# A change to a kernel

A Trainium2 kernel in raw Bass. Each change is traced through the code before it is run; then its result is given, and at the end why.

## The inputs

From the reference program:

~~~python
kernel_name = 'mk_xattn_seq_d4_seqx_r4_6c9fbd'
~~~

The reference program's inputs, by name, type and shape:

~~~text
x: float32 [16, 128, 512]
ctx_2048: float32 [16, 128, 512]
mask_1x1xSxS2_fc1: float32 [1, 1, 128, 128]
mask_Bx1xSxS2_ff1: float32 [16, 1, 128, 128]
mask_Bx1xSxS2_ff0: float32 [16, 1, 128, 128]
mask_BxS2_ik0: int32 [16, 128]
L0_xattn_ln1_s: float32 [512]
L0_xattn_ln1_b: float32 [512]
L0_xattn_w_qkv: float32 [512, 1536]
L0_xattn_b_qkv: float32 [1536]
L0_xattn_w_ao: float32 [512, 512]
L0_xattn_b_ao: float32 [512]
L0_xattn_ln2_s: float32 [512]
L0_xattn_ln2_b: float32 [512]
L0_xattn_w_q: float32 [512, 512]
L0_xattn_b_q: float32 [512]
L0_xattn_w_kv: float32 [512, 1024]
L0_xattn_b_kv: float32 [1024]
L0_xattn_w_co: float32 [512, 512]
L0_xattn_b_co: float32 [512]
L0_xattn_ln3_s: float32 [512]
L0_xattn_ln3_b: float32 [512]
L0_xattn_w1: float32 [512, 2048]
L0_xattn_b1: float32 [2048]
L0_xattn_w2: float32 [2048, 512]
L0_xattn_b2: float32 [512]
L1_xattn_Wq: float32 [512, 512]
L1_xattn_bq: float32 [512]
L1_xattn_Wk: float32 [512, 128]
L1_xattn_bk: float32 [128]
L1_xattn_Wv: float32 [512, 128]
L1_xattn_bv: float32 [128]
L1_xattn_Wo: float32 [512, 512]
L1_xattn_bo: float32 [512]
L1_xattn_gamma: float32 [512]
L1_xattn_beta: float32 [512]
L2_xattn_ln1_w: float32 [512]
L2_xattn_ln1_b: float32 [512]
L2_xattn_ln2_w: float32 [512]
L2_xattn_ln2_b: float32 [512]
L2_xattn_maa_x: float32 [512]
L2_xattn_maa_w1: float32 [512, 160]
L2_xattn_maa_w2: float32 [5, 32, 512]
L2_xattn_maa_stack: float32 [1, 5, 512]
L2_xattn_time_decay: float32 [512]
L2_xattn_td_w1: float32 [512, 64]
L2_xattn_td_w2: float32 [64, 512]
L2_xattn_u: float32 [32, 16, 1]
L2_xattn_Wr: float32 [512, 512]
L2_xattn_Wk: float32 [512, 512]
L2_xattn_Wv: float32 [512, 512]
L2_xattn_Wg: float32 [512, 512]
L2_xattn_Wo: float32 [512, 512]
L2_xattn_gn_w: float32 [512]
L2_xattn_gn_b: float32 [512]
L2_xattn_ffn_maa_k: float32 [512]
L2_xattn_ffn_maa_r: float32 [512]
L2_xattn_Wfk: float32 [512, 512]
L2_xattn_Wfr: float32 [512, 512]
L2_xattn_Wfv: float32 [512, 512]
L3_xattn_q_w: float32 [512, 512]
L3_xattn_q_b: float32 [512]
L3_xattn_kv_w: float32 [512, 1024]
L3_xattn_kv_b: float32 [1024]
L3_xattn_out_w: float32 [512, 512]
L3_xattn_out_b: float32 [512]
L3_xattn_postnorm_w: float32 [512]
L3_xattn_mlp_w1: float32 [512, 2048]
L3_xattn_mlp_b1: float32 [2048]
L3_xattn_mlp_w2: float32 [2048, 512]
L3_xattn_mlp_b2: float32 [512]
~~~

## The kernel

This version passes the check below. Parts that the changes do not touch are left out, as marked.

~~~python
from contextlib import ExitStack
import numpy as np
import concourse.bass as bass
from concourse import mybir
F32 = mybir.dt.float32
I32 = mybir.dt.int32
ALU = mybir.AluOpType
ACT = mybir.ActivationFunctionType
AX = mybir.AxisListType
B = 16
T = 128
D = 512
C = D // 128
SL = 2
NIT = B // SL
TT = SL * T
# ... lines 17 to 20 left out
NMIX = 5
DD = 64
# ... lines 23 to 35 stand in the diff
        engine.wait_ge(sem, count)
class Ring:
    def __init__(self, name, sem, banks, items):
        assert len(items) % len(banks) == 0
        self.banks, self.items = banks, {item: n for n, item in enumerate(items)}
# ... lines 41 to 45 left out
    def bank(self, item):
        return self.banks[self.index(item)]
    def full_sem(self, item):
        return self.full[self.index(item)]
    def free_sem(self, item):
        return self.free[self.index(item)]
# ... lines 52 to 57 left out
    def uses_with(self, it, item):
        return it * self.per_bank + self.items[item] // len(self.banks) + 1
    def wait_free(self, engine, it, start=None, read=()):
        need = {}
        for item in read:
# ... lines 63 to 65 left out
        for bank, uses in need.items():
# ... lines 67 to 75 left out
        if item in self.ahead:
# ... lines 77 to 82 left out
    def uses_with(self, it, item):
        return self.uses_before(it, item) + 1
# ... lines 85 to 106 left out
def bcast(ap, shape, axis):
    return ap.unsqueeze(axis).to_broadcast(shape)
def sequences(engine, it):
    return [it * SL + k if isinstance(it, int) else engine.snap(it * SL + k) for k in range(SL)]
def row_stats(nc, dve, rows, stats, touched, sems, it, eps, mean_square=False):
# ... lines 112 to 119 left out
    if mean_square:
        nc.vector.tensor_tensor(stats[:, :, 8:9], stats[:, :, 6:7], stats[:, :, 6:7], ALU.mult).then_inc(var_done, 1)
        dve.wait_ge(var_done, it * 2 + 1)
        nc.vector.scalar_tensor_tensor(stats[:, :, 9:10], stats[:, :, 8:9], eps, stats[:, :, 7:8],
                                       ALU.add, ALU.add).then_inc(var_done, 1)
    else:
        nc.vector.tensor_scalar(stats[:, :, 9:10], stats[:, :, 7:8], eps, None, ALU.add).then_inc(var_done, 2)
def rstd_on_pool(nc, pool, stats, rstd, minus_half, var_done, rstd_done, it):
# ... lines 128 to 134 stand in the diff
    NK = 2 * T if latent else T
    KB = NK // 128
    NH = 32 if grouped else 16
    HD = D // NH
    U = 2 * SL if grouped or latent else SL
    UPS = U // SL
    HU = NH // UPS
    DVE_COPIES, ACT_COPIES = (0, 1), (2, 3)
    PARTS = 2
    HP = HU // PARTS
    scale = cfg["scale"]
    Wq, Wk, Wv, Wo = weights
    ident, minus_half = const["ident"], const["minus_half"]
# ... lines 148 to 164 stand in the diff
        def ps(name, shape):
            return stack.enter_context(nc.psum_tensor(f"{kind}_{name}", shape, F32))
        sem = Semaphores(nc, kind, stack)
        x = sb("x", [128, SL, D])
        xres = sb("xres", [128, SL, D])
        xn = sb("xn", [128, SL, D]) if normed else None
# ... lines 171 to 183 stand in the diff
        S = sb("scores", [128, 2, 16, 128])
        negmax = sb("negmax", [128, 2, HU])
        rowsum = sb("rowsum", [128, SL, NH])
# ... lines 187 to 218 stand in the diff
        block = stack.enter_context(nc.Block())
        @block.sync
        def _(sp):
            def load(it, after=None):
# ... lines 223 to 232 left out
                for k in range(SL):
# ... lines 234 to 249 left out
                    else:
                        sp.dma_start(msk[:, k, :], mask[seq[k]]).then_inc(mask_loaded[k], 16)
            def store(it):
                seq = sequences(sp, it)
                for k in range(SL):
                    if grouped:
                        sp.wait_ge(y_done, it * SL + k + 1)
                    else:
# ... lines 258 to 263 stand in the diff
                load(it + 1, after=it)
                store(it)
            store(NIT - 1)
            sp.wait_ge(stored, 16 * B)
        @block.gpsimd
        def _(pool):
            def norm_scale(it):
                rstd_on_pool(nc, pool, stats, rstd, minus_half, norm_sems[2], rstd_done, it)
# ... lines 272 to 280 stand in the diff
                if kind == "self" and isinstance(it, int) and it == 0:
                    const["rows_load"].wait(pool)
                for k in range(SL):
# ... lines 284 to 286 left out
                    elif not isinstance(it, int) or it > 0:
                        pool.wait_ge(pj.free_sem(("out", k)), pj.uses_with(it - 1, ("out", k)))
                    nc.gpsimd.tensor_tensor(xres[:, k, :], x[:, k, :], row(cfg["bo"]), ALU.add)\
                        .then_inc(xres_done, 1)
                if normed:
                    add_bias(it, 0, 0)
                    if not last:
                        norm_scale(it + 1)
                    for part in range(1, PARTS):
# ... lines 296 to 301 stand in the diff
            if grouped:
                norm_scale(NIT - 1)
        @block.scalar
        def _(act):
# ... lines 306 to 310 left out
            def rows_features(it):
                for k in range(SL):
                    act.wait_ge(pj.full_sem(("x", k)), pj.uses_with(it, ("x", k)))
                    nc.scalar.copy(src_t[:, :, k, NK - T:NK],
                                   pj.bank(("x", k))[:, :].rearrange("p (c t) -> p c t", c=C))\
# ... lines 316 to 350 stand in the diff
                    nc.scalar.copy(PT[:, r, :, :], pt.bank((u, r))[:, :].rearrange("p (i t) -> p i t", i=4))\
                        .then_inc(pt.free_sem((u, r)), 1)
            def body(it, last=False):
                for u in range(U - 1):
# ... lines 355 to 362 stand in the diff
                    queries_keys(it + 1, "q")
                if last:
                    copy_probs(it, U - 2)
                exponentials(it, U - 1)
                if not last:
                    queries_keys(it + 1, "k" if normed else "qk")
# ... lines 369 to 377 stand in the diff
            run_iterations(act, body)
        @block.vector
        def _(dve):
# ... lines 381 to 386 stand in the diff
                row_stats(nc, dve, [x[:, k, :] for k in range(SL)], stats, touched, norm_sems, it, cfg["eps"])
            def norm_apply(it):
                dve.wait_ge(rstd_done, it + 1)
                if not isinstance(it, int) or it > 0:
                    dve.wait_ge(pj.full_sem(("x", 1)), pj.uses_with(it - 1, ("x", 1)))
                for k in range(SL):
                    nc.vector.tensor_scalar(xn[:, k, :], x[:, k, :], stats[:, k, 6:7], rstd[:, k, :],
                                            ALU.subtract, ALU.mult).then_inc(xn_done, 1)
            def rows_features(it):
                for k in range(SL):
                    dve.wait_ge(pj.full_sem(("x", k)), pj.uses_with(it, ("x", k)))
                    for c in range(C):
                        last = nc.vector.tensor_scalar(src_t[:, c, k, :], pj.bank(("x", k))[:, c * 128:c * 128 + 128],
# ... lines 400 to 411 stand in the diff
                row_stats(nc, dve, [xres[:, k, :] for k in range(SL)], stats, touched, norm_sems, it, cfg["eps"])
            def output_norm(it):
                dve.wait_ge(rstd_done, it + 1)
                for k in range(SL):
                    nc.vector.tensor_scalar(xres[:, k, :], xres[:, k, :], stats[:, k, 6:7], rstd[:, k, :],
                                            ALU.subtract, ALU.mult).then_inc(y_steps, 1)
                    dve.wait_ge(y_steps, it * 4 + 2 * k + 1)
                    nc.vector.tensor_tensor(xres[:, k, :], xres[:, k, :], row("g_gamma"), ALU.mult)\
# ... lines 420 to 423 left out
            def body(it, last=False):
                if not grouped:
                    for k in range(SL):
                        dve.wait_ge(mask_loaded[k], it * 16 + 16)
                        if latent:
                            wait_count(dve, scores_read, it * U)
                            nc.vector.tensor_scalar(bias[:, k, 0:T], key_mask[:, k, :], 0.0, -3.0e38,
                                                    ALU.is_equal, ALU.mult).then_inc(bias_done, 1)
                        else:
                            wait_count(dve, bias_added, it * U * PARTS)
                            nc.vector.tensor_scalar(bias[:, k, :], msk[:, k, :], 1.0, 10000.0,
                                                    ALU.subtract, ALU.mult).then_inc(bias_done, 1)
                def values(n):
# ... lines 437 to 446 stand in the diff
                    out, src = S[:, u % 2, :, :], sc[:, :, :].rearrange("p r (i t) -> p (r i) t", i=4)
                    if latent:
                        dve.wait_ge(bias_done, it * 2 + k + 1)
                        out = out.rearrange("p (a kb) t -> p a (kb t)", kb=2)
                        src = sc[:, :, :].rearrange("p r (i t) -> p (r i) t", i=2)
                        nc.vector.scalar_tensor_tensor(out, src, scale, bcast(bias[:, k, :], [128, 8, NK], 1),
                                                       ALU.mult, ALU.add).then_inc(scores_read, 1)
# ... lines 454 to 458 left out
                def row_max(u, parts=range(PARTS)):
                    for part in parts:
                        if normed:
# ... lines 462 to 486 stand in the diff
                        copy_probs(u - 1)
                    scale_and_mask(u)
# ... lines 489 to 502 left out
                    else:
# ... lines 504 to 511 left out
                                copy_probs(u - 1)
                        if grouped and u == 1 and not first_of_all:
# ... lines 514 to 520 stand in the diff
                    key_blocks(it + 1)
# ... lines 522 to 527 stand in the diff
                    else:
                        nc.vector.tensor_tensor(o[:, k, :], pj.bank(("out", k))[:, :], xres[:, k, :], ALU.add)\
# ... lines 530 to 541 left out
        def _(pe):
# ... lines 543 to 584 left out
            def body(it, last=False):
                def begin(item):
                    wait_count(pe, pj.free_sem(item), pj.uses_before(it, item))
                def project_values():
                    kv = ctx_sb if kind in ("cross", "group") else src_t
                    for n in range(v_items):
                        begin(("v", n))
                        k, kb = n // KB, n % KB
                        for c in range(C):
                            product = nc.tensor.matmul(pj.bank(("v", n))[:, 0:vw], kv[:, c, k, kb * 128:kb * 128 + 128],
                                                    Wv[:, c, :], start=c == 0, stop=c == C - 1)
                        product.then_inc(pj.full_sem(("v", n)), 1)
                def scores(u):
# ... lines 598 to 611 stand in the diff
                                m = i + (4 // KB) * (u % UPS)
                                product = nc.tensor.matmul(sc[:, r, i * NK:(i + 1) * NK],
                                                        q_t[32 * r:32 * r + 32, m, k * T:k * T + T],
                                                        k_t[32 * r:32 * r + 32, m, k * NK:(k + 1) * NK],
                                                        start=True, stop=True)
# ... lines 617 to 626 stand in the diff
                    pe.wait_ge(pt.free_sem((u, r)), pt.uses_with(it, (u, r)))
                    if r == 0:
                        if u % UPS == 0:
                            begin(("pv", k))
                        if u == 0:
# ... lines 632 to 650 stand in the diff
                    own_weights.wait(pe, 3)
                project_values()
                for u in range(U):
# ... lines 654 to 657 left out
                        transpose_probs(u, 1)
# ... lines 659 to 665 stand in the diff
                        project(it + 1)
# ... lines 667 to 683 stand in the diff
                    product.then_inc(pj.full_sem(("out", k)), 1)
# ... lines 685 to 687 left out
def mlp_phase(nc, cfg, const, x_in, x_out, x_res, weights, own_weights, next_weights):
    name, rms = cfg["name"], cfg["rms"]
    W1, W2 = weights
    ident, minus_half, vec, row = const["ident"], const["minus_half"], const["vec"], const["row"]
    with ExitStack() as stack:
        def sb(n, shape):
            return stack.enter_context(nc.sbuf_tensor(f"{name}_{n}", shape, F32))
        sem = Semaphores(nc, name, stack)
# ... lines 696 to 712 left out
        stored = sem("stored")
# ... lines 714 to 781 left out
            def normalise(it):
                for k in range(SL):
                    dve.wait_ge(x_loaded[k], it * 16 + 16)
                row_stats(nc, dve, [x[:, k, :] for k in range(SL)], stats, touched, norm_sems, it, cfg["eps"],
                          mean_square=rms)
                dve.wait_ge(rstd_done, it + 1)
                for k in range(SL):
                    if not isinstance(it, int) or it > 0:
                        dve.wait_ge(px.full_sem(("x", k)), px.uses_with(it - 1, ("x", k)))
                    if rms:
                        nc.vector.tensor_scalar(xn[:, k, :], x[:, k, :], rstd[:, k, :], None, ALU.mult)\
                            .then_inc(xn_done, 1)
                    else:
                        nc.vector.tensor_scalar(xn[:, k, :], x[:, k, :], stats[:, k, 6:7], rstd[:, k, :],
                                                ALU.subtract, ALU.mult).then_inc(xn_done, 1)
# ... lines 797 to 844 left out
def recurrence_phase(nc, const, x_in, x_out, ctx, state_t, weights, own_weights, next_weights):
    W, maa_w1, maa_w2a, maa_w2b, td_w1, td_w2 = weights
    ident, minus_half, vec, row = const["ident"], const["minus_half"], const["vec"], const["row"]
    MIX_AT = {1: 0, 0: 1, 2: 2, 3: 3, 4: 4}
    JH = HS // 2
    UNITS = [(m, jh) for m in range(C) for jh in range(2)]
    NU = len(UNITS)
    with ExitStack() as stack:
        def sb(n, shape, dt=F32):
            return stack.enter_context(nc.sbuf_tensor(f"rec_{n}", shape, dt))
        def ps(n, shape):
            return stack.enter_context(nc.psum_tensor(f"rec_{n}", shape, F32))
        sem = Semaphores(nc, "rec", stack)
# ... lines 858 to 875 left out
        k_t = sb("k_t", [128, SL, C, T])
# ... lines 877 to 882 left out
        A = sb("A", [128, JH, T])
        S = [sb(f"S{i}", [128, JH, T]) for i in range(2)]
# ... lines 885 to 915 left out
        stored = sem("stored")
# ... lines 917 to 1369 left out
            def begin(ring, s, item, read=()):
                ring.wait_free(pe, s.it, (item, s.k), [(other, s.k) for other in read])
            def done(ring, s, item, last):
                last.then_inc(ring.full_sem((item, s.k)), 1)
            def transpose(ring, s, item, src):
                for c in range(C):
                    last = nc.tensor.transpose(ring.bank((item, s.k))[:, c * 128:c * 128 + 128], src(c), ident)
                done(ring, s, item, last)
# ... lines 1378 to 1552 left out
    def __init__(self, sem, name, pairs, late=()):
        self.loads = [(sem(f"weights_{name}{n}"), dst, src, n in late) for n, (dst, src) in enumerate(pairs)]
    def start(self, engine, late=False):
        for loaded, dst, src, is_late in self.loads:
# ... lines 1557 to 1561 left out
def build(nc, a, out):
    with ExitStack() as stack:
        def sb(name, shape, dt=F32):
            return stack.enter_context(nc.sbuf_tensor(name, shape, dt))
        def sem(name):
            return stack.enter_context(nc.semaphore(name))
        rows_between = [nc.dram_tensor(f"rows_{n}", (B, T, D), F32, kind="Internal").ap() for n in "ABCDEF"]
        offsets, width = {}, 0
# ... lines 1570 to 1572 left out
        vectors = sb("vectors", [128, width])
        rows = sb("rows", [128, len(ROWS), D])
# ... lines 1575 to 1583 stand in the diff
        }
        def view(region, parts):
            at, out = 0, []
# ... lines 1587 to 1596 left out
        A_w = view(region_a, square)
        A_load = WeightLoad(sem, "A", list(zip(A_w, [a[f"A_w{i}"] for i in "qkvo"])), late=range(4))
        C_w, C_load = load("C", region_a, mlp, [a["C_w1"], a["C_w2"]])
# ... lines 1600 to 1602 left out
        E_load = WeightLoad(sem, "E", list(zip(E_w[:10], E_sources)) + [
# ... lines 1604 to 1608 left out
        setup = sem("setup")
        memset_done = sem("memset_done")
# ... lines 1611 to 1639 stand in the diff
            recurrence_phase(nc, const, rD, rE, a["s0"], a["state_t"],
                             (W, E_w[8], maa_w2a, maa_w2b, E_w[9], td_w2), E_load, F_load)
# ... lines 1642 to 1648 stand in the diff
def layout(i):
    g = {k: np.asarray(v) for k, v in i.items()}
    def w(m):
        return m.reshape(-1, 128, m.shape[1]).transpose(1, 0, 2)
    def cols(v):
        return v.reshape(-1, 128).T
    L0, L1, L2, L3 = (f"L{n}_xattn_" for n in range(4))
    qkv, kv = g[L0 + "w_qkv"], g[L0 + "w_kv"]
    bqkv, bkv = g[L0 + "b_qkv"], g[L0 + "b_kv"]
    pkv, pbkv = g[L3 + "kv_w"], g[L3 + "kv_b"]
# ... lines 1659 to 1679 stand in the diff
        "x": g["x"], "ctx_t": ctx.reshape(B, T, C, 128).transpose(0, 3, 2, 1),
        "state_t": ctx[:, 0:2, :].reshape(B, 2, C, 128).transpose(0, 3, 1, 2),
# ... lines 1682 to 1685 left out
        "rows": np.concatenate([row[n] for n in ROWS]).reshape(1, -1),
# ... lines 1687 to 1692 stand in the diff
        "D_wq": w(gq), "D_wk": w(g[L1 + "Wk"]), "D_wv": w(g[L1 + "Wv"]), "D_wo": w(g[L1 + "Wo"]),
        "maa_w1": w(g[L2 + "maa_w1"]), "maa_w2": g[L2 + "maa_w2"].reshape(NMIX * DM, D),
        "td_w1": w(g[L2 + "td_w1"]), "td_w2": g[L2 + "td_w2"],
# ... lines 1696 to 1701 stand in the diff
    return {k: np.ascontiguousarray(v) for k, v in a.items()}
# ... lines 1703 to 1713 left out
~~~

## The check

Each version is built for the chip and then run in the instruction-level simulator with its race detector on. The run must end, and the outputs must be finite and agree with the reference within bounds. A version can fail by a data race, a semaphore race, a deadlock, NaN or inf, wrong values, a read of memory that it has not written, or a refusal by the build. The simulator fills memory that was never written with NaN and refuses most reads of bytes that still belong to an earlier tile.

## Change 1, to the kernel above

~~~diff
--- before.py
+++ after.py
@@ -23,13 +23,13 @@
 HS = 16
 NHR = D // HS
 HPT = 128 // HS
-VECTORS = [("ln1_s", 4), ("ln1_b", 4), ("b_q0", 4), ("b_k0", 4), ("b_v0", 4),
-           ("ln2_s", 4), ("ln2_b", 4), ("b_q1", 4), ("b_k1", 4), ("b_v1", 4),
+VECTORS = [("ln1_s", 4), ("ln1_b", 4), ("b_q0", 4), ("b_k0", 4),
+           ("ln2_s", 4), ("ln2_b", 4), ("b_q1", 4), ("b_k1", 4),
            ("ln3_s", 4), ("ln3_b", 4), ("b1", 16),
-           ("g_bq", 4), ("g_bk", 1), ("g_bv", 4),
+           ("g_bq", 4), ("g_bk", 1),
            ("r_ln1_w", 4), ("r_ln1_b", 4), ("r_ln2_w", 4), ("r_ln2_b", 4), ("maa_x", 4),
            ("maa_stack", 20), ("time_decay", 4), ("u", 4), ("ffn_k", 4), ("ffn_r", 4),
-           ("p_bq", 4), ("p_bk", 4), ("p_bv", 4), ("p_norm", 4), ("p_b1", 16)]
+           ("p_bq", 4), ("p_bk", 4), ("p_norm", 4), ("p_b1", 16)]
 ROWS = ["b_ao", "b_co", "b2", "g_bo", "g_gamma", "g_beta", "gn_w", "gn_b", "p_bo", "p_b2"]
 def wait_count(engine, sem, count):
     if not isinstance(count, int) or count > 0:
@@ -128,7 +128,7 @@
     pool.wait_ge(var_done, it * 2 + 2)
     nc.gpsimd.tensor_tensor(rstd[:, :, 0:1], stats[:, :, 9:10], minus_half[:, 0:SL].unsqueeze(2), ALU.pow)\
         .then_inc(rstd_done, 1)
-def attention_phase(nc, cfg, const, x_in, x_out, ctx_t, mask, weights, own_weights, next_weights):
+def attention_phase(nc, cfg, const, x_in, x_out, ctx_t, mask, value_bias, weights, own_weights, next_weights):
     kind = cfg["kind"]
     normed = kind in ("self", "cross")
     grouped, latent = kind == "group", kind == "latent"
@@ -148,17 +148,15 @@
     vec, row = const["vec"], const["row"]
     def early_transposes(u):
         return latent or grouped and u > 0
-    def blocks(u):
-        out = []
-        for r in range(4):
-            for i in range(4):
-                if grouped:
-                    out.append(((4 * (r % 2) + i) * 4 + 2 * (u % 2) + r // 2, 0))
-                elif latent:
-                    out.append((4 * (2 * (u % 2) + i // 2) + r, i % 2))
-                else:
-                    out.append((4 * i + r, 0))
-        return out
+    def slots(b):
+        return [4 * r + b for r in range(4)]
+    def head_slots(j):
+        first = 4 * (j % 4) + KB * (j // 4)
+        return slice(first, first + KB)
+    def sum_column(u, j):
+        if grouped:
+            return (2 * (u % 2) + j // 8) * 8 + 2 * (j % 4) + j // 4 % 2
+        return 8 * (u % UPS) + j if latent else j
     with ExitStack() as stack:
         def sb(name, shape, dt=F32):
             return stack.enter_context(nc.sbuf_tensor(f"{kind}_{name}", shape, dt))
@@ -171,13 +169,14 @@
         stats = sb("stats", [128, SL, 10])
         rstd = sb("rstd", [128, SL, 1])
         touched = sb("touched", [128, 1])
+        v_bias = sb("v_bias", [128, D])
         src_t = sb("src_t", [128, C, SL, NK])
         ctx_sb = sb("ctx_t", [128, C, SL, T]) if kind in ("cross", "group") else None
         q_t = sb("q_t", [128, C, TT])
-        k_t = sb("k_t", [128, 1 if grouped else C, SL * NK])
-        k_diag = sb("k_diag", [128, SL, 8, T]) if grouped else None
+        k_t = sb("k_t", [128, C, SL * NK]) if not grouped else None
+        k_pair = sb("k_pair", [128, SL, 2, T]) if grouped else None
         vw = 128 if grouped else D
-        v = sb("v", [128, SL, KB, vw])
+        v = sb("v", [128, SL, KB, 256 if grouped else D])
         msk = sb("mask", [128, SL, NK]) if not latent else None
         bias = sb("bias", [128, SL, NK]) if not grouped else None
         key_mask = sb("key_mask", [128, SL, T], I32) if latent else None
@@ -187,32 +186,37 @@
         rinv = sb("rinv", [128, SL, NH])
         PT = sb("probs_t", [128, 4, 4, 128])
         o = sb("o", [128, SL, D])
+        ri = sb("ri", [128, D])
+        rinv_by_feature = sb("rinv_by_feature", [128, SL, D])
         o_t = sb("o_t", [128, SL, C, T])
         sc = ps("sc", [128, 4, BANK])
         pj_banks = [ps(f"pj{i}", [128, BANK]) for i in range(2)]
         pt_banks = [ps(f"pt{i}", [128, BANK]) for i in range(2)]
         k_items = v_items = 4 if latent else 2
-        early_ot = [("pv", 0), ("ot", 0)] if U == 4 else []
+        early_ot = [("pv", 0), ("ri", 0)] if U == 4 else []
         pj = AheadRing("pj", sem, pj_banks, before=[("v", n) for n in range(v_items)] + early_ot,
                        ahead=[("x", 0), ("x", 1), ("q", 0), ("q", 1)] + [("k", n) for n in range(k_items)],
-                       after=[(w, k) for w in ("pv", "ot", "out") for k in range(SL) if (w, k) not in early_ot])
+                       after=[item for item in [("pv", 0), ("ri", 0), ("pv", 1), ("ri", 1), ("out", 0), ("out", 1)]
+                              if item not in early_ot])
         pt = Ring("pt", sem, pt_banks, [(u, r) for u in range(U) for r in range(4)])
         x_loaded = [sem(f"x_loaded{k}") for k in range(SL)]
         ctx_loaded = [sem(f"ctx_loaded{k}") for k in range(SL)]
         mask_loaded = [sem(f"mask_loaded{k}") for k in range(SL)]
         stored = sem("stored")
+        v_bias_loaded = sem("v_bias_loaded")
         norm_sems = (sem("stat_done"), sem("aggr_done"), sem("var_done"))
         rstd_done = sem("rstd_done")
         xn_done = sem("xn_done")
         xres_done = sem("xres_done")
         bias_done = sem("bias_done")
-        diag_done = sem("diag_done")
+        padded = sem("padded")
         scores_ready = sem("scores_ready")
         scores_read = sem("scores_read")
         bias_added = sem("bias_added")
         max_done = sem("max_done")
         exp_done = sem("exp_done")
         rinv_done = sem("rinv_done")
+        rinv_spread = sem("rinv_spread")
         y_steps = sem("y_steps")
         y_done = sem("y_done")
         stack.callback(sem.clear)
@@ -258,6 +262,7 @@
                         sp.wait_ge(pj.free_sem(("out", k)), pj.uses_with(it, ("out", k)))
                     sp.dma_start(x_out[seq[k]], o[:, k, :]).then_inc(stored, 16)
             load(0)
+            sp.dma_start(v_bias[:, :], value_bias.to_broadcast([128, D])).then_inc(v_bias_loaded, 16)
             load(1, after=0)
             store(0)
             with sp.Fori(1, NIT - 1) as it:
@@ -272,9 +277,15 @@
             def add_bias(it, u, part):
                 pool.wait_ge(bias_done, it * 2 + u + 1)
                 pool.wait_ge(scores_read, it * U + u + 1)
-                at = slice(part * HP, (part + 1) * HP)
-                nc.gpsimd.tensor_tensor(S[:, u, at, :], S[:, u, at, :], bcast(bias[:, u, :], [128, HP, T], 1),
+                half = S[:, u, :, :].rearrange("p (r h) t -> p r h t", r=4)[:, :, 2 * part:2 * part + 2, :]
+                nc.gpsimd.tensor_tensor(half, half,
+                                        bias[:, u, :].unsqueeze(1).unsqueeze(1).to_broadcast([128, 4, 2, T]),
                                         ALU.add).then_inc(bias_added, 1)
+            def spread_inverse(it, k):
+                pool.wait_ge(rinv_done, it * 2 + k + 1)
+                by_head = bcast(rinv[:, k, :], [128, NH, HD], 2)
+                nc.gpsimd.tensor_tensor(rinv_by_feature[:, k, :].rearrange("p (h d) -> p h d", h=NH),
+                                        by_head, bcast(const["ones"][:, 0:NH], [128, NH, HD], 2), ALU.mult).then_inc(rinv_spread, 1)
             def body(it, last=False):
                 if grouped and not (isinstance(it, int) and it == 0):
                     norm_scale(it - 1)
@@ -296,6 +307,8 @@
                         add_bias(it, 0, part)
                     for part in range(PARTS):
                         add_bias(it, 1, part)
+                for k in range(SL):
+                    spread_inverse(it, k)
             if normed:
                 norm_scale(0)
             run_iterations(pool, body)
@@ -316,35 +329,27 @@
                         .then_inc(pj.free_sem(("x", k)), 1)
             def queries_keys(it, part=("q", "k")):
                 for w, n_items, bias_name in (("q", 2, cfg["bq"]), ("k", k_items, cfg["bk"])):
-                    for n in range(n_items if w in part else 0):
+                    for n in range(n_items if w in part and not (w == "k" and grouped) else 0):
                         act.wait_ge(pj.full_sem((w, n)), pj.uses_with(it, (w, n)))
                         bank = pj.bank((w, n))
-                        if w == "k" and grouped:
-                            last = nc.scalar.activation(k_t[:, 0, n * T:(n + 1) * T], bank[:, 0:T],
-                                                        ACT.Identity, bias=vec(bias_name, 0))
-                        else:
-                            per = 1 if w == "k" and latent else 2
-                            width = TT if w == "q" else SL * NK
-                            dst = q_t if w == "q" else k_t
-                            for i in range(per):
-                                last = nc.scalar.activation(dst[:, n * per + i, :], bank[:, i * width:(i + 1) * width],
-                                                            ACT.Identity, bias=vec(bias_name, n * per + i))
+                        per = 1 if w == "k" and latent else 2
+                        width = TT if w == "q" else SL * NK
+                        dst = q_t if w == "q" else k_t
+                        for i in range(per):
+                            last = nc.scalar.activation(dst[:, n * per + i, :], bank[:, i * width:(i + 1) * width],
+                                                        ACT.Identity, bias=vec(bias_name, n * per + i))
                         last.then_inc(pj.free_sem((w, n)), 1)
             def exponentials(it, u):
                 if u % UPS == 0:
                     wait_count(act, rinv_done, it * 2)
-                for j, h in enumerate([h for h, kb in blocks(u) if kb == 0]):
+                for j in range(HU):
                     if j % HP == 0:
                         act.wait_ge(max_done, (it * U + u) * PARTS + j // HP + 1)
-                    nc.scalar.activation(S[:, u % 2, j * KB:(j + 1) * KB, :], S[:, u % 2, j * KB:(j + 1) * KB, :],
-                                         ACT.Exp, bias=negmax[:, u % 2, j:j + 1],
-                                         accum_out=rowsum[:, u // UPS, h:h + 1]).then_inc(exp_done, 1)
-            def output_features(it, k):
-                act.wait_ge(pj.full_sem(("ot", k)), pj.uses_with(it, ("ot", k)))
-                for c in range(C):
-                    last = nc.scalar.activation(o_t[:, k, c, :], pj.bank(("ot", k))[:, c * 128:c * 128 + 128],
-                                                ACT.Identity, bias=vec(cfg["bv"], c))
-                last.then_inc(pj.free_sem(("ot", k)), 1)
+                    at = head_slots(j)
+                    nc.scalar.activation(S[:, u % 2, at, :], S[:, u % 2, at, :],
+                                         ACT.Exp, bias=negmax[:, u % 2, at.start // KB:at.start // KB + 1],
+                                         accum_out=rowsum[:, u // UPS, sum_column(u, j):sum_column(u, j) + 1])\
+                        .then_inc(exp_done, 1)
             def copy_probs(it, u):
                 for r in ACT_COPIES:
                     act.wait_ge(pt.full_sem((u, r)), pt.uses_with(it, (u, r)))
@@ -355,8 +360,6 @@
                     if not normed and u > 0:
                         copy_probs(it, u - 1)
                     exponentials(it, u)
-                if early_ot:
-                    output_features(it, 0)
                 if not normed and not last:
                     rows_features(it + 1)
                 if normed and not last:
@@ -369,9 +372,6 @@
                 if not last:
                     copy_probs(it, U - 2)
                 copy_probs(it, U - 1)
-                if not early_ot:
-                    output_features(it, 0)
-                output_features(it, 1)
             if not normed:
                 rows_features(0)
             queries_keys(0)
@@ -381,6 +381,10 @@
             if latent:
                 nc.vector.memset(bias[:, :, T:NK], 0.0).then_inc(y_steps, 1)
                 dve.wait_ge(y_steps, 1)
+            if grouped:
+                nc.vector.memset(v[:, :, :, :], 0.0).then_inc(padded, 1)
+                dve.wait_ge(padded, 1)
+            dve.wait_ge(v_bias_loaded, 16)
             def norm_stats(it):
                 for k in range(SL):
                     dve.wait_ge(x_loaded[k], it * 16 + 16)
@@ -400,12 +404,14 @@
                                                        vec(cfg["ln_s"], c), vec(cfg["ln_b"], c), ALU.mult, ALU.add)
                     last.then_inc(pj.free_sem(("x", k)), 1)
             def key_blocks(it):
-                for k in range(SL):
-                    dve.wait_ge(pj.free_sem(("k", k)), pj.uses_with(it, ("k", k)))
-                    wait_count(dve, scores_ready, it * U)
-                    nc.vector.tensor_tensor(k_diag[:, k, :, :], bcast(k_t[:, 0, k * T:k * T + T], [128, 8, T], 1),
-                                            bcast(const["head_mask"], [128, 8, T], 2), ALU.mult)\
-                        .then_inc(diag_done, 1)
+                wait_count(dve, scores_ready, it * U)
+                for k in range(SL):
+                    dve.wait_ge(pj.full_sem(("k", k)), pj.uses_with(it, ("k", k)))
+                    for i in range(2):
+                        last = nc.vector.tensor_scalar(k_pair[:, k, i, :], pj.bank(("k", k))[:, 0:T],
+                                                       vec(cfg["bk"], 0), const["parity"][:, i:i + 1],
+                                                       ALU.add, ALU.mult)
+                    last.then_inc(pj.free_sem(("k", k)), 1)
             def output_stats(it):
                 for k in range(SL):
                     dve.wait_ge(pj.free_sem(("out", k)), pj.uses_with(it, ("out", k)))
@@ -437,10 +443,16 @@
                     dve.wait_ge(pj.full_sem(("v", n)), pj.uses_with(it, ("v", n)))
                     bank = pj.bank(("v", n))
                     if grouped:
-                        dst, src = v[:, n, 0, :], bank[:, 0:128]
+                        for i in range(2):
+                            pairs = "p (a i d) -> p a i d"
+                            last = nc.vector.tensor_tensor(
+                                v[:, n, 0, :].rearrange(pairs, i=2, d=32)[:, :, i, 16 * i:16 * i + 16],
+                                bank[:, 0:128].rearrange(pairs, i=2, d=16)[:, :, i, :],
+                                v_bias[:, 0:128].rearrange(pairs, i=2, d=16)[:, :, i, :], ALU.add)
+                        last.then_inc(pj.free_sem(("v", n)), 1)
                     else:
-                        dst, src = v[:, n // KB, n % KB, :], bank[:, :]
-                    nc.vector.tensor_copy(dst, src).then_inc(pj.free_sem(("v", n)), 1)
+                        nc.vector.tensor_tensor(v[:, n // KB, n % KB, :], bank[:, :], v_bias[:, :], ALU.add)\
+                            .then_inc(pj.free_sem(("v", n)), 1)
                 def scale_and_mask(u):
                     k = u // UPS
                     dve.wait_ge(scores_ready, it * U + u + 1)
@@ -462,25 +474,26 @@
                             dve.wait_ge(bias_added, (it * U + u) * PARTS + part + 1)
                         else:
                             dve.wait_ge(scores_read, it * U + u + 1)
-                        nc.vector.tensor_reduce(out=negmax[:, u % 2, part * HP:(part + 1) * HP],
-                                                in_=S[:, u % 2, part * HP * KB:(part + 1) * HP * KB, :]
-                                                .rearrange("p (h b) t -> p h (b t)", b=KB),
+                        heads = slice(part * HP // 4, (part + 1) * HP // 4)
+                        nc.vector.tensor_reduce(out=negmax[:, u % 2, :].rearrange("p (r h) -> p r h", r=4)[:, :, heads],
+                                                in_=S[:, u % 2, :, :].rearrange("p (r h b) t -> p r h (b t)", r=4, b=KB)
+                                                [:, :, heads, :],
                                                 op=ALU.max, axis=AX.X, negate=True).then_inc(max_done, 1)
                 def copy_probs(u):
                     for r in DVE_COPIES:
                         dve.wait_ge(pt.full_sem((u, r)), pt.uses_with(it, (u, r)))
                         nc.vector.tensor_copy(PT[:, r, :, :], pt.bank((u, r))[:, :].rearrange("p (i t) -> p i t", i=4))\
                             .then_inc(pt.free_sem((u, r)), 1)
-                def normalise(k):
+                def invert_sums(k):
                     dve.wait_ge(exp_done, it * U * HU + (k + 1) * UPS * HU)
                     nc.vector.reciprocal(rinv[:, k, :], rowsum[:, k, :]).then_inc(rinv_done, 1)
-                    dve.wait_ge(rinv_done, it * 2 + k + 1)
+                def normalise(k):
+                    dve.wait_ge(pj.full_sem(("ri", k)), pj.uses_with(it, ("ri", k)))
+                    nc.vector.tensor_copy(ri[:, :], pj.bank(("ri", k))[:, :]).then_inc(pj.free_sem(("ri", k)), 1)
+                    dve.wait_ge(pj.free_sem(("ri", k)), pj.uses_with(it, ("ri", k)))
                     dve.wait_ge(pj.full_sem(("pv", k)), pj.uses_with(it, ("pv", k)))
-                    wait_count(dve, stored, it * 32)
-                    nc.vector.tensor_tensor(o[:, k, :].rearrange("p (h d) -> p h d", h=NH),
-                                            pj.bank(("pv", k))[:, :].rearrange("p (h d) -> p h d", h=NH),
-                                            bcast(rinv[:, k, :], [128, NH, HD], 2), ALU.mult)\
-                        .then_inc(pj.free_sem(("pv", k)), 1)
+                    nc.vector.tensor_tensor(o_t[:, k, :, :].rearrange("p c t -> p (c t)"), pj.bank(("pv", k))[:, :],
+                                            ri[:, :], ALU.mult).then_inc(pj.free_sem(("pv", k)), 1)
                 first_of_all = isinstance(it, int) and it == 0
                 for u in range(U):
                     if u > 0 and early_transposes(u - 1):
@@ -514,7 +527,9 @@
                             output_stats(it - 1)
                             output_norm(it - 1)
                         if u % UPS == 0:
+                            invert_sums(u // UPS - 1)
                             normalise(u // UPS - 1)
+                invert_sums(SL - 1)
                 copy_probs(U - 1)
                 normalise(SL - 1)
                 if grouped and not last:
@@ -522,6 +537,8 @@
                 for k in range(SL):
                     dve.wait_ge(pj.full_sem(("out", k)), pj.uses_with(it, ("out", k)))
                     dve.wait_ge(xres_done, it * 2 + k + 1)
+                    if not grouped:
+                        wait_count(dve, stored, it * 32)
                     if grouped:
                         nc.vector.tensor_tensor(xres[:, k, :], pj.bank(("out", k))[:, :], xres[:, k, :], ALU.add)\
                             .then_inc(pj.free_sem(("out", k)), 1)
@@ -598,14 +615,13 @@
                     k = u // UPS
                     for item in pj.latest([("q", 0), ("q", 1)] + [("k", i) for i in range(k_items)]):
                         pe.wait_ge(pj.free_sem(item), pj.uses_with(it, item))
-                    if grouped:
-                        pe.wait_ge(diag_done, it * 2 + k + 1)
                     wait_count(pe, scores_read, it * U + u)
                     if grouped:
-                        for r in range(4):
-                            j, half = 2 * (u % 2) + r // 2, r % 2
-                            product = nc.tensor.matmul(sc[:, r, :], q_t[:, j, k * T:k * T + T],
-                                                    k_diag[:, k, 4 * half:4 * half + 4, :], start=True, stop=True)
+                        for i in range(2):
+                            for r in range(4):
+                                product = nc.tensor.matmul(sc[:, r, i * 256:(i + 1) * 256],
+                                                           q_t[32 * r:32 * r + 32, 2 * (u % 2) + i, k * T:k * T + T],
+                                                           k_pair[32 * r:32 * r + 32, k, :, :], start=True, stop=True)
                     else:
                         for i in range(4 // KB):
                             for r in range(4):
@@ -617,10 +633,10 @@
                     product.then_inc(scores_ready, 1)
                 def transpose_probs(u, r):
                     wait_count(pe, pt.free_sem((u, r)), pt.uses_before(it, (u, r)))
-                    pe.wait_ge(exp_done, it * U * HU + u * HU + (r + 1) * HU // 4)
-                    for i in range(4):
+                    pe.wait_ge(exp_done, it * U * HU + u * HU + (4 * (r // 2 + 1) if latent else 4 * (r + 1)))
+                    for i, slot in enumerate(slots(r)):
                         product = nc.tensor.transpose(pt.bank((u, r))[:, i * 128:i * 128 + 128],
-                                                   S[:, u % 2, 4 * r + i, :], ident)
+                                                   S[:, u % 2, slot, :], ident)
                     product.then_inc(pt.full_sem((u, r)), 1)
                 def weigh_values(u, r):
                     k = u // UPS
@@ -632,19 +648,23 @@
                             for item in pj.latest([("v", n) for n in range(v_items)]):
                                 if pj.index(item) != pj.index(("pv", 0)):
                                     pe.wait_ge(pj.free_sem(item), pj.uses_with(it, item))
-                    for i, (h, kb) in enumerate(blocks(u)[4 * r:4 * r + 4]):
-                        f = (h // 4) * HD if grouped else h * HD
-                        product = nc.tensor.matmul(pj.bank(("pv", k))[:, h * HD:(h + 1) * HD], PT[:, r, i, :],
-                                                v[:, k, kb, f:f + HD], start=kb == 0, stop=kb == KB - 1)
+                    first = not (grouped or latent) or r % 2 == 0
+                    final = not (grouped or latent) or r % 2 == 1
+                    chunk = r if normed else 2 * (u % 2) + r // 2
+                    for i in range(4):
+                        f = (2 * i + r % 2) * 32 if grouped else (4 * chunk + i) * 32
+                        product = nc.tensor.matmul(
+                            pj.bank(("pv", k))[32 * i:32 * i + 32, chunk * 128:chunk * 128 + 128],
+                            v[:, k, r % 2 if latent else 0, f:f + 32], PT[:, r, i, :], start=first, stop=final)
                     if u % UPS == UPS - 1 and r == 3:
                         product.then_inc(pj.full_sem(("pv", k)), 1)
-                def transpose_output(k):
-                    begin(("ot", k))
-                    pe.wait_ge(pj.free_sem(("pv", k)), pj.uses_with(it, ("pv", k)))
+                def spread_sums(k):
+                    begin(("ri", k))
+                    pe.wait_ge(rinv_spread, it * 2 + k + 1)
                     for c in range(C):
-                        product = nc.tensor.transpose(pj.bank(("ot", k))[:, c * 128:c * 128 + 128],
-                                                   o[:, k, c * 128:c * 128 + 128], ident)
-                    product.then_inc(pj.full_sem(("ot", k)), 1)
+                        product = nc.tensor.transpose(pj.bank(("ri", k))[:, c * 128:c * 128 + 128],
+                                                      rinv_by_feature[:, k, c * 128:c * 128 + 128], ident)
+                    product.then_inc(pj.full_sem(("ri", k)), 1)
                 scores(0)
                 if isinstance(it, int) and it == 0:
                     own_weights.wait(pe, 2)
@@ -659,7 +679,7 @@
                     if u + 1 < U:
                         scores(u + 1)
                     if u + 2 == U and early_ot:
-                        transpose_output(0)
+                        spread_sums(0)
                         if not last:
                             transpose_rows(it + 1)
                     if u + 2 == U and not last:
@@ -667,17 +687,17 @@
                     if not early_transposes(u):
                         transpose_probs(u, 0)
                         transpose_probs(u, 1)
+                    if normed and u == 1:
+                        spread_sums(0)
                     for r in (2, 3):
                         weigh_values(u, r - 2)
                         transpose_probs(u, r)
                     weigh_values(u, 2)
                     weigh_values(u, 3)
-                if not early_ot:
-                    transpose_output(0)
-                transpose_output(1)
+                spread_sums(1)
                 for k in range(SL):
                     begin(("out", k))
-                    pe.wait_ge(pj.free_sem(("ot", k)), pj.uses_with(it, ("ot", k)))
+                    pe.wait_ge(pj.free_sem(("pv", k)), pj.uses_with(it, ("pv", k)))
                     for c in range(C):
                         product = nc.tensor.matmul(pj.bank(("out", k))[:, :], o_t[:, k, c, :], Wo[:, c, :],
                                                 start=c == 0, stop=c == C - 1)
@@ -1575,9 +1595,11 @@
         ident = sb("ident", [128, 128])
         head_mask = sb("head_mask", [128, HPT])
         minus_half = sb("minus_half", [128, NHR])
+        parity = sb("parity", [128, 2])
+        ones = sb("ones", [128, NHR])
         region_a = sb("region_a", [128, 8 * C * D + C * (NMIX * DM + DD) + 3 * D])
         const = {
-            "ident": ident[:, :], "minus_half": minus_half, "head_mask": head_mask[:, :],
+            "ident": ident[:, :], "minus_half": minus_half, "head_mask": head_mask[:, :], "parity": parity, "ones": ones,
             "vec": lambda name, c: vectors[:, offsets[name] + c:offsets[name] + c + 1],
             "row": lambda name: rows[:, ROWS.index(name), :],
             "sel_dram": a["sel"],
@@ -1611,29 +1633,31 @@
         with nc.Block() as block:
             @block.sync
             def _(sp):
-                pairs = [(vectors[:, :], a["vectors"]), (ident[:, :], a["ident"]), (head_mask[:, :], a["head_mask"])]
+                pairs = [(vectors[:, :], a["vectors"]), (ident[:, :], a["ident"]), (head_mask[:, :], a["head_mask"]),
+                         (parity[:, :], a["parity"])]
                 for dst, src in pairs:
                     sp.dma_start(dst, src).then_inc(setup, 16)
                 sp.wait_ge(setup, 16 * len(pairs))
             @block.gpsimd
             def _(pool):
                 nc.gpsimd.memset(minus_half[:, :], -0.5).then_inc(memset_done, 1)
+                nc.gpsimd.memset(ones[:, :], 1.0).then_inc(memset_done, 1)
         SELF = dict(kind="self", scale=32 ** -0.5, eps=1e-5, ln_s="ln1_s", ln_b="ln1_b", bq="b_q0", bk="b_k0",
-                    bv="b_v0", bo="b_ao")
+                    bo="b_ao")
         CROSS = dict(kind="cross", scale=32 ** -0.5, eps=1e-5, ln_s="ln2_s", ln_b="ln2_b", bq="b_q1", bk="b_k1",
-                     bv="b_v1", bo="b_co")
-        GROUP = dict(kind="group", scale=16 ** -0.5, eps=1e-6, bq="g_bq", bk="g_bk", bv="g_bv", bo="g_bo")
-        LATENT = dict(kind="latent", scale=1.0 / 32, bq="p_bq", bk="p_bk", bv="p_bv", bo="p_bo")
+                     bo="b_co")
+        GROUP = dict(kind="group", scale=16 ** -0.5, eps=1e-6, bq="g_bq", bk="g_bk", bo="g_bo")
+        LATENT = dict(kind="latent", scale=1.0 / 32, bq="p_bq", bk="p_bk", bo="p_bo")
         ctx_t = a["ctx_t"]
         rA, rB, rC, rD, rE, rF = rows_between
         with nc.sbuf_tensor("region_b", [128, 4 * C * D], F32) as region_b:
             B_w, B_load = load("B", region_b, square, [a[f"B_w{i}"] for i in "qkvo"])
             D_w, D_load = load("D", region_b, [(C, D), (C, 128), (C, 128), (C, D)], [a[f"D_w{i}"] for i in "qkvo"])
-            attention_phase(nc, SELF, const, a["x"], rA, ctx_t, a["mask_self"], A_w, A_load, B_load)
-            attention_phase(nc, CROSS, const, rA, rB, ctx_t, a["mask_cross"], B_w, B_load, C_load)
+            attention_phase(nc, SELF, const, a["x"], rA, ctx_t, a["mask_self"], a["bv_self"], A_w, A_load, B_load)
+            attention_phase(nc, CROSS, const, rA, rB, ctx_t, a["mask_cross"], a["bv_cross"], B_w, B_load, C_load)
             mlp_phase(nc, dict(name="mlp", rms=False, eps=1e-5, ln_s="ln3_s", ln_b="ln3_b", b1="b1", b2="b2"),
                       const, rB, rC, None, C_w, C_load, D_load)
-            attention_phase(nc, GROUP, const, rC, rD, ctx_t, a["mask_group"], D_w, D_load, E_load)
+            attention_phase(nc, GROUP, const, rC, rD, ctx_t, a["mask_group"], a["bv_group"], D_w, D_load, E_load)
         with nc.sbuf_tensor("F_query_key", [128, 2 * C * D], F32) as F_query_key:
             F_w, F_load = load("F", F_query_key, square[:2], [a["F_wq"], a["F_wk"]])
             W = dict(zip(rec_names, E_w))
@@ -1642,7 +1666,7 @@
             with nc.sbuf_tensor("F_value_out", [128, 2 * C * D], F32) as F_value_out:
                 late_w = view(F_value_out, square[2:])
                 F_load.loads += WeightLoad(sem, "F_late", list(zip(late_w, [a["F_wv"], a["F_wo"]])), late=(0, 1)).loads
-                attention_phase(nc, LATENT, const, rE, rF, ctx_t, a["key_mask"], F_w + late_w, F_load,
+                attention_phase(nc, LATENT, const, rE, rF, ctx_t, a["key_mask"], a["bv_latent"], F_w + late_w, F_load,
                                 G_load)
         mlp_phase(nc, dict(name="pmlp", rms=True, eps=1e-6, ln_s="p_norm", b1="p_b1", b2="p_b2"),
                   const, rF, out, rE, G_w, G_load, None)
@@ -1659,21 +1683,22 @@
     ctx = g["ctx_2048"]
     gq = g[L1 + "Wq"].reshape(D, 8, 4, 16).transpose(0, 2, 1, 3).reshape(D, D)
     gbq = g[L1 + "bq"].reshape(8, 4, 16).transpose(1, 0, 2).reshape(D)
-    gbv = np.broadcast_to(g[L1 + "bv"].reshape(8, 1, 16), (8, 4, 16)).reshape(D)
+    gbv = np.pad(g[L1 + "bv"], (0, D - 128))
     vec = {
-        "ln1_s": g[L0 + "ln1_s"], "ln1_b": g[L0 + "ln1_b"], "b_q0": bqkv[:D], "b_k0": bqkv[D:2 * D], "b_v0": bqkv[2 * D:],
-        "ln2_s": g[L0 + "ln2_s"], "ln2_b": g[L0 + "ln2_b"], "b_q1": g[L0 + "b_q"], "b_k1": bkv[:D], "b_v1": bkv[D:],
+        "ln1_s": g[L0 + "ln1_s"], "ln1_b": g[L0 + "ln1_b"], "b_q0": bqkv[:D], "b_k0": bqkv[D:2 * D],
+        "ln2_s": g[L0 + "ln2_s"], "ln2_b": g[L0 + "ln2_b"], "b_q1": g[L0 + "b_q"], "b_k1": bkv[:D],
         "ln3_s": g[L0 + "ln3_s"], "ln3_b": g[L0 + "ln3_b"], "b1": g[L0 + "b1"],
-        "g_bq": gbq, "g_bk": g[L1 + "bk"], "g_bv": gbv,
+        "g_bq": gbq, "g_bk": g[L1 + "bk"],
         "r_ln1_w": g[L2 + "ln1_w"], "r_ln1_b": g[L2 + "ln1_b"], "r_ln2_w": g[L2 + "ln2_w"], "r_ln2_b": g[L2 + "ln2_b"],
         "maa_x": g[L2 + "maa_x"], "maa_stack": g[L2 + "maa_stack"].reshape(-1), "time_decay": g[L2 + "time_decay"],
         "u": g[L2 + "u"].reshape(-1), "ffn_k": g[L2 + "ffn_maa_k"], "ffn_r": g[L2 + "ffn_maa_r"],
-        "p_bq": g[L3 + "q_b"], "p_bk": pbkv[0::2], "p_bv": pbkv[1::2], "p_norm": g[L3 + "postnorm_w"],
+        "p_bq": g[L3 + "q_b"], "p_bk": pbkv[0::2], "p_norm": g[L3 + "postnorm_w"],
         "p_b1": g[L3 + "mlp_b1"],
     }
     row = {"b_ao": g[L0 + "b_ao"], "b_co": g[L0 + "b_co"], "b2": g[L0 + "b2"], "g_bo": g[L1 + "bo"],
            "g_gamma": g[L1 + "gamma"], "g_beta": g[L1 + "beta"], "gn_w": g[L2 + "gn_w"], "gn_b": g[L2 + "gn_b"],
            "p_bo": g[L3 + "out_b"], "p_b2": g[L3 + "mlp_b2"]}
+    bv = {"self": bqkv[2 * D:], "cross": bkv[D:], "group": gbv, "latent": pbkv[1::2]}
     p = np.arange(128)
     sel = (p[:, None, None] == (p[None, None, :] // HS) * HS + np.arange(HS)[None, :, None]).astype(np.float32)
     a = {
@@ -1687,6 +1712,7 @@
         "ident": np.eye(128, dtype=np.float32),
         "head_mask": (p[:, None] // HS == np.arange(HPT)[None, :]).astype(np.float32),
         "sel": sel.reshape(128, HS * 128),
+        "parity": (p[:, None] // HS % 2 == np.arange(2)[None, :]).astype(np.float32),
         "A_wq": w(qkv[:, :D]), "A_wk": w(qkv[:, D:2 * D]), "A_wv": w(qkv[:, 2 * D:]), "A_wo": w(g[L0 + "w_ao"]),
         "B_wq": w(g[L0 + "w_q"]), "B_wk": w(kv[:, :D]), "B_wv": w(kv[:, D:]), "B_wo": w(g[L0 + "w_co"]),
         "C_w1": w(g[L0 + "w1"]), "C_w2": w(g[L0 + "w2"]),
@@ -1696,6 +1722,8 @@
         "F_wq": w(g[L3 + "q_w"]), "F_wk": w(pkv[:, 0::2]), "F_wv": w(pkv[:, 1::2]), "F_wo": w(g[L3 + "out_w"]),
         "G_w1": w(g[L3 + "mlp_w1"]), "G_w2": w(g[L3 + "mlp_w2"]),
     }
+    for kind, bias in bv.items():
+        a["bv_" + kind] = bias.reshape(1, D)
     for name, key in (("k", "Wk"), ("v", "Wv"), ("r", "Wr"), ("g", "Wg"), ("o", "Wo"),
                       ("fk", "Wfk"), ("fr", "Wfr"), ("fv", "Wfv")):
         a["E_w" + name] = w(g[L2 + key].T)
~~~

### Trace

1. Hunks in order.
- `VECTORS` loses the value-bias columns.
- `attention_phase` takes `value_bias`.
- `blocks` gives way to `slots`, `head_slots` and `sum_column`.
- New SBUF: `v_bias`, `k_pair`, `ri`, `rinv_by_feature`; `v` is 256 wide when grouped; `k_diag` goes.
- The `pj` ring has `ri` in place of `ot`, in the order pv0, ri0, pv1, ri1, out0, out1.
- Semaphores: `v_bias_loaded`, `padded` and `rinv_spread` are new; `diag_done` goes.
- SP loads `v_bias`. Pool's `add_bias` takes strided halves, and Pool gains `spread_inverse`.
- ACT: grouped keys and `output_features` go, and `exponentials` is reindexed.
- DVE: `padded` memset, `key_blocks` from PSUM, value bias add, `row_max` slices, `invert_sums`, `normalise` into `o_t`.
- PE: grouped scores, `transpose_probs`, transposed `weigh_values`, `spread_sums`.
- Setup adds `parity` and `ones`. `layout` drops the `b_v` vectors and adds `bv_*` and `parity`.

2. Do the parts of `row_max` match the exponentials? Normed: HU=16, HP=8, KB=1. `head_slots(j)` gives 0,4,8,12,1,5,9,13 for j=0..7. Part 0 takes `heads = slice(0, 2)` of each group of four, so slots 4r and 4r+1, which are the same eight. Latent: HP=4, KB=2. j=0..3 covers slots 0-1, 4-5, 8-9, 12-13, and negmax columns 0,2,4,6, which `slice(0, 1)` of (r=4, h=2) writes. Both agree, and `add_bias` covers the same halves.

3. Are the transposes late enough? Normed `slots(r)` needs j=4r..4r+3, and the wait is `4 * (r + 1)`. Latent r=0,1 need j=0..3 and r=2,3 need j=4..7; the waits are 4,4,8,8. Enough.

4. Normed data path. Slot 4r+i holds head 4i+r, since q and k rows 32r of chunk i are used. `slots(b)` gathers heads 4b..4b+3, and `weigh_values` uses f=(4b+i)*32 and writes partitions 32i of chunk b, which is feature order. `sum_column` gives j, and slot 4(j%4)+j//4 holds head j. The latent case gives chunk 2(u%2)+r//2 and key block r%2, with column 8(u%2)+j; also consistent.

5. Accumulation flags. The Trainium skill's PSUM page says a first matmul clears the bank's bits on the quadrants written. Grouped and latent start at even r and add at odd r on the same chunk, with no other start in that quadrant between them. Completed chunks keep their data. No partial sum is lost.

6. Ring and deadlock. Normed banks: pv0 in 0, ri0 in 1, pv1 in 0, ri1 in 1, out0 in 0, out1 in 1. At u=1 PE runs `transpose_probs(1,0)`, `(1,1)`, then `spread_sums(0)`, which waits for `rinv_spread` it*2+1. Pool gives it after `rinv_done`, which DVE gives before it enters `normalise(0)`. Those two transposes need part 0 of `row_max(1)`. In a middle trip pv0 cannot finish until ACT's `copy_probs(it, 0)`, which follows `exponentials(it, 1)`, so the passing code must already do `row_max(1)` before `normalise(0)`. With U=4, the place of `row_max(2)` and of the early transposes lies in omitted lines; that stays undecided.

7. Overwrites. Pool rewrites `rinv_by_feature[:, k]` after the next `rinv_done`. DVE issues that increment after `normalise(k)` waited for ri full, hence after PE read the buffer. The same chain covers `rinv`. `o_t` is rewritten after DVE waited for `out` full of the preceding iteration. `ri` is written and then awaited through `pj.free_sem(("ri", k))` before its read. These are ordered.

8. Added first reads. `v_bias` is read after `dve.wait_ge(v_bias_loaded, 16)`. The zero gaps in grouped `v` come from the memset, awaited with `padded`. `k_pair` is read by PE after the `k` free wait and rewritten after `scores_ready` reaches (it+1)*4. `parity` is DMAed and `setup` awaits 64. Pool operands are all SBUF, and each DVE instruction has at most one PSUM tensor.

9. Grouped scores. `gq` reorders query columns (8,4,16) to (4,8,16): chunk g, partition 16*kv+d. `sc[:, r, i * 256...]` uses chunk g=2(u%2)+i and `k_pair` halves for kv=2r and 2r+1. So slot 4r+b holds g=2(u%2)+b//2, kv=2r+b%2. The scores are right.

10. Grouped values. `PT[:, b, i]` is kv=2i+b%2, and f=(2i+b%2)*32 selects the padded value block whose 16 live columns sit at 16*(kv%2). The output lands in chunk g at partitions 32i+16*(kv%2)+d = 16*kv+d. `sum_column` gives g*8+kv, so `ri` scales the same order. `o_t[16*kv+d, k, g, :]` is thus in order (g, kv, d).

11. Which order does the output projection expect? Before the change `blocks` gave h=(4*(r%2)+i)*4+2*(u%2)+r//2 = kv*4+g, and `o` was filled at h*16, in order (kv, g, d). The old `gbv` as (8,4,16) confirms it. That order met `"D_wo": w(g[L1 + "Wo"])`, where `w` puts row c*128+p at [p, c]. After the change the projection is still `o_t[:, k, c, :], Wo[:, c, :]`, and the `D_wo` line stands in no hunk.

12. With numbers: kv=1, g=0, d=0 sits at chunk 0, partition 16, and multiplies Wo row 16. Its own row is (1*4+0)*16 = 64. Row 16 belongs to kv=0, g=1. Only features whose two orders coincide meet their own row. Could a load permute it? D_w is built from `[a[f"D_w{i}"] for i in "qkvo"]` through `(dst, src)` pairs, and the `view` has the plain shape (C, D). The query permutation applies to `gq` and `gbq` alone. Nothing printed undoes the new order.

13. Does something hide it? The result gets the residual `xres`, then normalisation with `g_gamma`; a wrong linear mix survives this, for all tokens, and goes on to recurrence and latent phases. The numbers stay finite.

14. Weighing. Certain on every schedule is the grouped output projection with its weight rows in another order than `o_t`. Possible only are a U=4 ordering cycle in omitted lines, and a space refusal whose total cannot be formed. The waits traced for new buffers hold. The forecast is finite wrong values from the group attention onward.

Verdict before the run: it gives wrong values (chance of passing: 4 in 100).

### Result

The version deadlocked.

~~~text
DeadlockException: Deadlock detected!
simulate(): machine quiescent with 29 timeline(s) still parked — deadlock:
  core 0 I-3787: parked on SemWait { wait: SyncWait { sync_type: semaphore, id: 163, ant_name: Some("group_y_done"), wait_mode: sem_ge_imm, wait_value: Some(1), wait_reg: None }, receive_overhead_ns: 0 }
  core 0 I-3894: parked on SemWait { wait: SyncWait { sync_type: semaphore, id: 243, ant_name: Some("group_var_done"), wait_mode: sem_ge_reg, wait_value: None, wait_reg: Some("Pool_tmp_3891") }, receive_overhead_ns: 35 }
  core 0 I-4047: parked on SemWait { wait: SyncWait { sync_type: semaphore, id: 229, ant_name: Some("group_pt_full0"), wait_mode: sem_ge_imm, wait_value: Some(6), wait_reg: None }, receive_overhead_ns: 8 }
  core 0 I-4368: parked on SemWait { wait: SyncWait { sync_type: semaphore, id: 229, ant_name: Some("group_pt_full0"), wait_mode: sem_ge_imm, wait_value: Some(7), wait_reg: None }, receive_overhead_ns: 7 }
[cut]
~~~

## Trying a fix

The cut message parks one wait at `group_pt_full0` 6, item (2,2), and one at 7, item (3,0), which DVE's `copy_probs(U - 1)` awaits in iteration 0. PE has projected (k,0) and (k,1) for iteration 1; `weigh_values(2, 0)` calls `begin(("pv", 1))`, on (k,0)'s bank. Change 1 moved that bank's release from ACT to DVE's `key_blocks(it + 1)`, but left the call behind `copy_probs(U - 1)`, which needs PE transposes from behind `begin`: a cycle. The release must come after the last `row_max` but before that copy; `scores(3)` already precedes the projection. Moving the one call supplies this and keeps the direct PSUM evacuation. Steps 11 and 12 found a second fault, hidden here: `D_wo` must take (g, kv, d) row order.

~~~diff
--- before.py
+++ after.py
@@ -531,8 +531,8 @@
                             normalise(u // UPS - 1)
                 invert_sums(SL - 1)
+                if grouped and not last:
+                    key_blocks(it + 1)
                 copy_probs(U - 1)
                 normalise(SL - 1)
-                if grouped and not last:
-                    key_blocks(it + 1)
                 for k in range(SL):
                     dve.wait_ge(pj.full_sem(("out", k)), pj.uses_with(it, ("out", k)))
@@ -1717,5 +1717,6 @@
         "B_wq": w(g[L0 + "w_q"]), "B_wk": w(kv[:, :D]), "B_wv": w(kv[:, D:]), "B_wo": w(g[L0 + "w_co"]),
         "C_w1": w(g[L0 + "w1"]), "C_w2": w(g[L0 + "w2"]),
-        "D_wq": w(gq), "D_wk": w(g[L1 + "Wk"]), "D_wv": w(g[L1 + "Wv"]), "D_wo": w(g[L1 + "Wo"]),
+        "D_wq": w(gq), "D_wk": w(g[L1 + "Wk"]), "D_wv": w(g[L1 + "Wv"]),
+        "D_wo": w(g[L1 + "Wo"].reshape(8, 4, 16, D).transpose(1, 0, 2, 3).reshape(D, D)),
         "maa_w1": w(g[L2 + "maa_w1"]), "maa_w2": g[L2 + "maa_w2"].reshape(NMIX * DM, D),
         "td_w1": w(g[L2 + "td_w1"]), "td_w2": g[L2 + "td_w2"],
~~~

DVE now frees both key banks before it waits for the last unit's transposes, and `scores_ready` still guards `k_pair`. ACT frees the query banks after `exponentials(it, 3)`, which needs nothing later on DVE. The permuted output weights match `o_t`. No count or space total changes. The remaining risk is the latent phase, whose DVE order rests partly on left-out lines, and a race the deadlock hid; both seem less likely than a pass. Chance of passing: 80 in 100.

The patched version failed with a data race.

~~~text
RaceCondition: Single-core race (core 0)
WRITE(group_o) without proper synchronization with prior op READ(group_o) that updates group_stored to 208, but this WRITE only waited on group_stored >= 192. The prior op is SDMA packets on HWDGE queue of SP (qSPDynamicHW) engines 0,1,2,3,4,5,6,7,8,9,10,11,12,13,14,15 (#211 on engine 0).
Prior Instruction I-3858 :  SP DMACopy out=[dt.float32@rows_D_set:R[SP_tmp_3856][[512, 128], [1, 512]], R64[SP_bcreg1_lo:SP_bcreg1_hi]] in=[dt.float32@group_o_set:[[1024, 128], [1, 512]], R64[SP_bcreg1_lo:SP_bcreg1_hi]] queue=qSPDynamicHW mode=Copy oob_is_err=True cce_op=AluOpType.bypass single_packet=False ant_dge_precooked=True  update:S[group_stored]+=16
[cut]
~~~

### A second try, on top of the first

The first fault is gone: the group phase now gets as far as its thirteenth store, and a race shows that the deadlock hid. The cut message says the DMA that brings `group_stored` to 208 reads `group_o`, while a later write has waited only for 192. As 208 is 13 * 16, the reader is iteration 6's store of k=0; iteration 7's result needs 7 * 32 = 224. The writer is likely `output_norm`'s last step in left-out lines. Change 1 dropped `wait_count(dve, stored, it * 32)` from `normalise` and restored it before the output additions only under `if not grouped:`. There the grouped result goes to `xres`, but `output_norm(it)` later reuses `o`. Waiting for every kind before the additions covers it, with the former count.

~~~diff
--- before.py
+++ after.py
@@ -538,6 +538,5 @@
                     dve.wait_ge(pj.full_sem(("out", k)), pj.uses_with(it, ("out", k)))
                     dve.wait_ge(xres_done, it * 2 + k + 1)
-                    if not grouped:
-                        wait_count(dve, stored, it * 32)
+                    wait_count(dve, stored, it * 32)
                     if grouped:
                         nc.vector.tensor_tensor(xres[:, k, :], pj.bank(("out", k))[:, :], xres[:, k, :], ALU.add)\
~~~

DVE now waits in iteration `it` for both stores of every earlier iteration before `output_norm(it)` can write `o`. Those stores need only `output_norm(it - 1)`, already run at u == 1, so no cycle appears; later increments depend on a later `y_done`, hence come after the wait. The risk left is the latent phase or a value fault not yet reached, since the run stopped in the group phase. Chance of passing: 82 in 100.

The patched version passed the check.

The run confirms the moved call and the restored wait, and bears out the group and latent phases in the simulator; the patched version was not run on a chip. No run tested the `D_wo` hunk alone. The patch cures the faults. The try placed the late writer of `o` by a guess at left-out lines. "Those stores need only `output_norm(it - 1)`" is false: SP also runs `load(it, after=it - 1)` before the last of them. The body of iteration `it` needs that load anyway, so this adds no cycle. The grouped additions into `xres` now also wait for stores of `o`, an order they do not need themselves; by the code a wait at the start of `output_norm(it)` would serve.

## Why change 1 failed

The code gives the first rule: each engine stops at its own wait, so a bank must be freed ahead of any wait that needs its next user. Before the change ACT's `queries_keys` freed the key banks ahead of ACT's `copy_probs(it, U - 2)`. A chip would hang too; the hang page of the Trainium skill names unsatisfiable waits as a cause (not run).

The second rule: an engine's instruction may rewrite a buffer that a DMA reads only when it is ordered after that DMA's completion, as by a wait for its full completion count. The wait in `normalise` had guarded the grouped `o`, though it stood before another write.

The trace in hindsight. Step 6 is the miss. It traced only the normed ring and set U=4 aside as undecided because of omitted lines. The deciding ones are printed: the `AheadRing` lists, `begin(("pv", k))` at `u % UPS == 0`, `project(it + 1)`, and `key_blocks(it + 1)` after `normalise(SL - 1)`. Step 8 checked who reads and rewrites `k_pair`, and did not ask who waits for the bank that `key_blocks` frees.

Step 7 passed over the removed `wait_count(dve, stored, it * 32)`. It returned only under `if not grouped:`, so the grouped `o`, which the store sends out, lost its guard.

Steps 11 and 12 were right about the row order of `D_wo`, which the patched version reorders. Step 14 ranked that fault first, but a deadlock in the first trip of the group phase comes before any output is compared.

To carry over. When a change moves the freeing of a PSUM ring bank to another engine, list what that engine must finish first, and check that the producer can supply it before its own wait for that bank, separately for each phase kind. When it removes a wait, look for every later write that the wait also guarded.
